# A change to a kernel

A Trainium2 kernel in raw Bass. Each change is traced through the code before it is run; then its result is given, and at the end why.

## The inputs

From the reference program:

~~~python
kernel_name = 'mk_dlrm_tower_d1_rec_r8_78af04'
~~~

The reference program's inputs, by name, type and shape:

~~~text
dense_ctx: float32 [2048, 16]
ids: int32 [2048, 32]
tbl_0: float32 [1000, 64]
tbl_1: float32 [1000, 64]
tbl_2: float32 [12500, 64]
tbl_3: float32 [125000, 64]
tbl_4: float32 [1250, 64]
tbl_5: float32 [125000, 64]
tbl_6: float32 [125000, 64]
tbl_7: float32 [12500, 64]
tbl_8: float32 [1000, 64]
tbl_9: float32 [1250, 64]
tbl_10: float32 [12500, 64]
tbl_11: float32 [12500, 64]
tbl_12: float32 [1250, 64]
tbl_13: float32 [12500, 64]
tbl_14: float32 [1000, 64]
tbl_15: float32 [12500, 64]
tbl_16: float32 [1250, 64]
tbl_17: float32 [1250, 64]
tbl_18: float32 [1000, 64]
tbl_19: float32 [1000, 64]
tbl_20: float32 [1250, 64]
tbl_21: float32 [12500, 64]
tbl_22: float32 [1000, 64]
tbl_23: float32 [1000, 64]
tbl_24: float32 [1250, 64]
tbl_25: float32 [1250, 64]
tbl_26: float32 [12500, 64]
tbl_27: float32 [1000, 64]
tbl_28: float32 [1000, 64]
tbl_29: float32 [1250, 64]
tbl_30: float32 [1000, 64]
tbl_31: float32 [1000, 64]
W_top1: float32 [512, 512]
b_top1: float32 [512]
W_top2: float32 [512, 256]
b_top2: float32 [256]
W_top3: float32 [256, 1]
L0_rec_kernel: float32 [64, 496, 64]
~~~

## The kernel

This version passes the check below.

~~~python
import numpy as np
import concourse.bass as bass
from concourse import mybir
from contextlib import ExitStack
F32 = mybir.dt.float32
F32R = mybir.dt.float32r
U32 = mybir.dt.uint32
ALU = mybir.AluOpType
ACT = mybir.ActivationFunctionType
B = 2048
F = 32
D = 64
H = D // 2
N1, N2 = 512, 256
CTX = 16
NB = 256
NCH = B // NB
BT = NB // 128
GF = 4
NG = F // GF
NP = F // 2
KCOLS = F * (F - 1) // 2 * D
KPIECE = 1024
NPIECE = KCOLS // KPIECE
NZ = 4
XR, PR, UR, ER, SR, WR = 3, 6, 4, 4, 2, 2
LAG = 5
FOLD_EVERY = 2
SELW = 64
LEAVES = (4, 3, 2, 1)
FC = 512
def owner_columns():
    at, col = {}, 0
    for i in range(F):
        for g in [i // GF] + list(range(i // GF)):
            n = min(GF, i - GF * g)
            at[i, g] = (col, n)
            col += 2 * n * H
    return at
class Event:
    def __init__(self, kind, pair, leaf):
        self.kind, self.pair, self.leaf = kind, pair, leaf
        self.owners = {"cross": [(0, 0, 4), (1, 1, 4)], "inner": [(0, 0, 2), (1, 1, 3)],
                       "single": [(0, 1, 1)]}[kind]
def event_plan():
    events = []
    for g in range(NG):
        a, b = 2 * g, 2 * g + 1
        cross = [[Event("cross", m, leaf) for leaf in range(g)] for m in (a, b)]
        inner, single = Event("inner", b, g), Event("single", a, g)
        if g == NG - 1:
            events += cross[0] + [single] + cross[1] + [inner]
        elif g == 5:
            events += cross[0] + [inner, single] + cross[1]
        else:
            events += cross[0] + cross[1] + [inner, single]
    d, inner_slot = 0, {}
    for ev in events:
        if ev.kind != "single":
            ev.slot = d
            d += 1
            if ev.kind == "inner":
                inner_slot[ev.leaf] = ev.slot
    for ev in events:
        if ev.kind == "single":
            ev.slot = inner_slot[ev.leaf]
    assert d == NZ * 16
    return events, inner_slot
EVENTS, INNER_SLOT = event_plan()
NE = len(EVENTS)
NBATCH = NE // 2
SLOTS = NZ * 16
def z_place(slot, owner, k):
    return slot // 16, 32 * (2 * (slot % 2) + owner) + 4 * (slot // 2 % 8) + k
Z_LAST = [max(n // 2 for n, ev in enumerate(EVENTS) if ev.slot // 16 == z) for z in range(NZ)]
assert all(EVENTS[2 * b + 2].slot // 16 == z + 1 for z, b in enumerate(Z_LAST[:-1]))
PREFETCH = [("U", 0, 58), ("U", 1, 60), ("U", 2, 65), ("Q", 0, 66), ("Q", 1, 68)]
PREPS = [("U", 3, 0), ("U", 4, 2), ("U", 5, 3), ("Q", 2, 4)]
for _g in range(3, NG):
    PREPS += [("U", 2 * _g, _g * (_g - 1)), ("U", 2 * _g + 1, _g * (_g - 1) + 2), ("Q", _g, _g * (_g - 1) + 4)]
NPREP = len(PREFETCH) + len(PREPS)
ORDER = {(k, n): i for i, (k, n, _) in enumerate(PREFETCH + PREPS)}
SPLITS = {m: e - 2 for k, m, e in PREPS if k == "U" and m > 3}
SPLITS_NEXT = {0: 56, 1: 58, 2: 63, 3: 70}
MLP_AT = [7, 9, 11, 13, 15, 17, 19]
WEIGHTS_AT = [1, 3, 8, 10, 12, 14]
M1, M2 = N1 // 128, N2 // 128
NMLP = M1 + M2 + 1
FOLDED = [b for b in range(NBATCH) if b % FOLD_EVERY == FOLD_EVERY - 1
          and all(ev.kind == "cross" for ev in EVENTS[2 * b:2 * b + 2])]
NFOLD = len(FOLDED)
LAST_EVENT = {m: max(n for n, ev in enumerate(EVENTS) if ev.pair == m) for m in range(NP)}
LAST_LEAF = {g: max(n for n, ev in enumerate(EVENTS) if ev.leaf == g) for g in range(NG)}
FIRST_EVENT = {m: min(n for n, ev in enumerate(EVENTS) if ev.pair == m) for m in range(NP)}
FIRST_LEAF = {g: min(n for n, ev in enumerate(EVENTS) if ev.leaf == g) for g in range(NG)}
KAT = owner_columns()
def pieces_needed(e):
    end = max(KAT[2 * ev.pair + f, ev.leaf][0] + KAT[2 * ev.pair + f, ev.leaf][1] * H + 128
              for ev in EVENTS[:e + 1] for _, f, _ in ev.owners)
    return min(NPIECE, -(-end // KPIECE))
def pieces_at(e):
    before = 0 if e < 0 else pieces_needed(min(e + 3, NE - 1))
    upto = pieces_needed(min(e + 4, NE - 1)) if e < NE - 1 else NPIECE
    return range(before, upto)
def count(chunk, per_chunk, k):
    return chunk * per_chunk + k
def positive(chunk, per_chunk, k):
    return not isinstance(chunk, int) or count(chunk, per_chunk, k) > 0
def dlrm_tower(nc, dense_t, ids, tables, w1, b1, w2, b2, w3, kmat, ident_in, sel_in, out):
    ids_v = ids.rearrange("(c t p) f -> c p t f", t=BT, p=128)
    dense_v = dense_t.rearrange("f (c b) -> c f b", b=NB)
    out_v = out.rearrange("(c b) o -> c o b", b=NB)
    ctx = ExitStack()
    with ctx:
        def sb(name, shape, dt=F32):
            return ctx.enter_context(nc.sbuf_tensor(name, shape, dt))
        def sem(name):
            return ctx.enter_context(nc.semaphore(name))
        split_k = sb("split_k", [128, KCOLS], F32R)
        leaf_q = sb("leaf_q", [128, NG, 2 * NB])
        emb_hl = sb("emb_hl", [128, UR, 2, NB], F32R)
        emb_lh = sb("emb_lh", [128, UR, 2, NB], F32R)
        rows_hl = sb("rows_hl", [128, 2, BT, 2, 2 * D])
        rows = sb("rows", [128, ER, BT, GF, D])
        prod = sb("prod", [128, PR, 2, 2, NB])
        zs = sb("zs", [128, NZ, NB])
        spare = sb("spare", [128, SR * KPIECE])
        weights = spare[:, 0:WR * NZ * 128].rearrange("p (r k n) -> p r k n", r=WR, k=NZ)
        h1 = spare[:, WR * NZ * 128:].rearrange("p (m b) -> p m b", m=M1)
        sel = sb("sel", [128, len(LEAVES), SELW])
        ident = sb("ident", [128, 128])
        ids_sb = sb("ids_sb", [128, BT, F], U32)
        b1_sb = sb("b1_sb", [128, M1])
        b2_sb = sb("b2_sb", [128, M2])
        w3_sb = sb("w3_sb", [128, M2])
        h2 = zs[:, 0:M2, :]
        y_row = h1[0:1, 0, :]
        tiles = [ctx.enter_context(nc.psum_tensor(f"tile{i}", [128, 2 * FC], F32)) for i in range(XR)]
        zacc = ctx.enter_context(nc.psum_tensor("zacc", [128, FC], F32))
        misc = ctx.enter_context(nc.psum_tensor("misc", [128, FC], F32))
        consts_in = sem("consts_in")
        weights_in = [sem(f"weights_in{i}") for i in range(WR)]
        ids_in = sem("ids_in")
        slot_free = sem("slot_free")
        block_free = sem("block_free")
        row_ready = sem("row_ready")
        gathered = [sem(f"gathered{i}") for i in range(ER)]
        staged = [sem(f"staged{i}") for i in range(SR)]
        k_high = sem("k_high")
        k_low = sem("k_low")
        high_made = sem("high_made")
        low_made = sem("low_made")
        prep_filled = sem("prep_filled")
        prep_kept = sem("prep_kept")
        swapped = [sem(f"swapped{i}") for i in range(UR)]
        tile_done = sem("tile_done")
        mult_done = sem("mult_done")
        folded = sem("folded")
        selected = sem("selected")
        z_kept = sem("z_kept")
        dense_in = sem("dense_in")
        mlp_filled = sem("mlp_filled")
        mlp_kept = sem("mlp_kept")
        out_stored = sem("out_stored")
        block = ctx.enter_context(nc.Block())
        def staging(p):
            return spare[:, (p % SR) * KPIECE:(p % SR + 1) * KPIECE]
        @block.gpsimd
        def _(pool):
            def load_ids(c):
                pool.dma_start(ids_sb[:], ids_v[c]).then_inc(ids_in, 16)
                pool.wait_ge(ids_in, count(c, 16, 16))
            def gather(c, g):
                prev, pg = (c, g - ER) if g >= ER else (c - 1, g - ER + NG)
                if positive(prev, NP, 2 * pg + 2):
                    pool.wait_ge(low_made, count(prev, NP, 2 * pg + 2))
                if positive(prev, NPREP, ORDER["Q", pg] + 1):
                    pool.wait_ge(prep_filled, count(prev, NPREP, ORDER["Q", pg] + 1))
                pool.sem_inc(slot_free, 1)
                for f in range(GF):
                    for t in range(BT):
                        field = GF * g + f
                        pool.indirect_dma_start(
                            rows[:, g % ER, t, f, :], None, tables[field],
                            bass.IndirectOffsetOnAxis(ap=ids_sb[:, t, field:field + 1], axis=0),
                        ).then_inc(gathered[g % ER], 16)
            def chunk(c, last):
                for g in range(2, NG):
                    gather(c, g)
                if not last:
                    for g in range(NG - ER, NG):
                        pool.wait_ge(gathered[g % ER], count(c, 2 * GF * BT * 16, 2 * GF * BT * 16))
                    load_ids(c + 1)
                    gather(c + 1, 0)
                    gather(c + 1, 1)
            load_ids(0)
            gather(0, 0)
            gather(0, 1)
            chunk(0, False)
            with pool.Fori(1, NCH - 1) as c:
                chunk(c, False)
            chunk(NCH - 1, True)
        @block.sync
        def _(sp):
            def stage(p):
                if positive(0, 0, p - SR + 1):
                    sp.wait_ge(k_low, count(0, 0, p - SR + 1))
                src = kmat[:, p * KPIECE:(p + 1) * KPIECE]
                sp.dma_start(staging(p)[0:D], src).then_inc(staged[p % SR], 16)
                sp.dma_start(staging(p)[D:2 * D], src).then_inc(staged[p % SR], 16)
            def swap(c, m):
                sp.wait_ge(prep_kept, count(c, NPREP, ORDER["U", m] + 1))
                s = m % UR
                sp.dma_start(emb_lh[0:D, s].bitcast(F32), emb_hl[D:2 * D, s].bitcast(F32)).then_inc(swapped[s], 16)
                sp.dma_start(emb_lh[D:2 * D, s].bitcast(F32), emb_hl[0:D, s].bitcast(F32)).then_inc(swapped[s], 16)
            def load_dense(c, z):
                sp.wait_ge(z_kept, count(c, NZ, z + 1))
                sp.sem_inc(block_free, 1)
                for g, slot in INNER_SLOT.items():
                    if slot // 16 == z:
                        row = z_place(slot, 0, 3)[1]
                        sp.dma_start(zs[row:row + 33:32, z, :], dense_v[c, 2 * g:2 * g + 2, :]).then_inc(dense_in, 16)
            def load_weights(c, step):
                if step >= WR:
                    sp.wait_ge(mlp_filled, count(c, NMLP, step - WR + 1))
                src = w1[step] if step < M1 else w2[step - M1]
                sp.dma_start(weights[:, step % WR], src).then_inc(weights_in[step % WR], 16)
            def store(c):
                sp.wait_ge(mlp_kept, count(c, NMLP, NMLP))
                sp.sem_inc(row_ready, 1)
                sp.dma_start(out_v[c], y_row).then_inc(out_stored, 16)
            def chunk(c, first, last):
                for e in range(NE):
                    if first:
                        for p in pieces_at(e):
                            if p + SR < NPIECE:
                                stage(p + SR)
                    for kind, m, at in PREPS:
                        if kind == "U" and at == e:
                            swap(c, m)
                    for kind, m, at in PREFETCH:
                        if kind == "U" and at == e and not last:
                            swap(c + 1, m)
                    for z in range(NZ):
                        if e == 2 * Z_LAST[z] + LAG:
                            load_dense(c, z)
                        if e == 2 * Z_LAST[z] + LAG - NE and not first:
                            load_dense(c - 1, z)
                    if e in WEIGHTS_AT and not first:
                        load_weights(c - 1, WEIGHTS_AT.index(e))
                    if e == MLP_AT[-1] and not first:
                        store(c - 1)
            for p in range(SR):
                stage(p)
            sp.dma_start(ident[:], ident_in).then_inc(consts_in, 16)
            sp.dma_start(sel[:], sel_in).then_inc(consts_in, 16)
            sp.dma_start(b1_sb[:], b1).then_inc(consts_in, 16)
            sp.dma_start(b2_sb[:], b2).then_inc(consts_in, 16)
            sp.dma_start(w3_sb[:], w3).then_inc(consts_in, 16)
            for p in pieces_at(-1):
                if p + SR < NPIECE:
                    stage(p + SR)
            for m in range(3):
                swap(0, m)
            chunk(0, True, False)
            sp.wait_ge(k_low, NPIECE)
            with sp.Fori(1, NCH - 1) as c:
                chunk(c, False, False)
            chunk(NCH - 1, False, True)
            load_dense(NCH - 1, NZ - 1)
            for step in range(M1 + M2):
                load_weights(NCH - 1, step)
            store(NCH - 1)
            sp.wait_ge(out_stored, 16 * NCH)
        @block.scalar
        def _(act):
            def k_high_part(p):
                act.wait_ge(staged[p % SR], 32 * (p // SR + 1))
                nc.scalar.copy(split_k[:, p * KPIECE:(p + 1) * KPIECE], staging(p)).then_inc(k_high, 1)
            def high_part(c, m):
                g = m // 2
                act.wait_ge(gathered[g % ER], count(c, 2 * GF * BT * 16, (g // ER + 1) * GF * BT * 16))
                prev, pm = (c, m - 2) if m >= 2 else (c - 1, m - 2 + NP)
                if positive(prev, NPREP, ORDER["U", pm] + 1):
                    act.wait_ge(prep_filled, count(prev, NPREP, ORDER["U", pm] + 1))
                f = GF // 2 * (m % 2)
                nc.scalar.copy(rows_hl[:, m % 2, :, :, 0:D].bitcast(F32R),
                               rows[:, g % ER, :, f:f + 2, :]).then_inc(high_made, 1)
            def keep_prep(c, kind, n):
                act.wait_ge(prep_filled, count(c, NPREP, ORDER[kind, n] + 1))
                if kind == "U":
                    prev, pm = (c, n - UR) if n >= UR else (c - 1, n - UR + NP)
                    if positive(prev, NE, LAST_EVENT[pm] + 1):
                        act.wait_ge(tile_done, count(prev, NE, LAST_EVENT[pm] + 1))
                    nc.scalar.copy(emb_hl[:, n % UR].rearrange("p f b -> p (f b)"), misc[:, :]).then_inc(prep_kept, 1)
                else:
                    if positive(c - 1, NE, LAST_LEAF[n] + 1):
                        act.wait_ge(mult_done, count(c - 1, NE, LAST_LEAF[n] + 1))
                    nc.scalar.copy(leaf_q[:, n], misc[:, :]).then_inc(prep_kept, 1)
            def keep_z(c, z):
                act.wait_ge(selected, count(c, NBATCH, Z_LAST[z] + 1))
                if positive(c, NMLP, 0):
                    act.wait_ge(mlp_filled, count(c, NMLP, 0))
                nc.scalar.copy(zs[:, z, :], zacc[:, 0:NB]).then_inc(z_kept, 1)
            def keep_mlp(c, step):
                act.wait_ge(mlp_filled, count(c, NMLP, step + 1))
                if step < M1:
                    if step == 0:
                        if positive(c, 16, 0):
                            act.wait_ge(out_stored, count(c, 16, 0))
                    nc.scalar.activation(h1[:, step, :], misc[:, 0:NB], ACT.Relu,
                                         bias=b1_sb[:, step:step + 1]).then_inc(mlp_kept, 1)
                elif step < M1 + M2:
                    k = step - M1
                    nc.scalar.activation(h2[:, k, :], misc[:, 0:NB], ACT.Relu,
                                         bias=b2_sb[:, k:k + 1]).then_inc(mlp_kept, 1)
                else:
                    nc.scalar.copy(y_row, misc[0:1, 0:NB]).then_inc(mlp_kept, 1)
            def chunk(c, first, last):
                for e in range(NE):
                    for m, at in SPLITS.items():
                        if at == e:
                            high_part(c, m)
                    for m, at in SPLITS_NEXT.items():
                        if at == e and not last:
                            high_part(c + 1, m)
                    if first:
                        for p in pieces_at(e):
                            k_high_part(p)
                    for z in range(NZ):
                        if e == 2 * Z_LAST[z] + LAG:
                            keep_z(c, z)
                        if e == 2 * Z_LAST[z] + LAG - NE and not first:
                            keep_z(c - 1, z)
                    for kind, n, at in PREPS:
                        if at == e:
                            keep_prep(c, kind, n)
                    for kind, n, at in PREFETCH:
                        if at == e and not last:
                            keep_prep(c + 1, kind, n)
                    if e in MLP_AT and not first:
                        keep_mlp(c - 1, MLP_AT.index(e))
            for p in pieces_at(-1):
                k_high_part(p)
            high_part(0, 0)
            high_part(0, 1)
            keep_prep(0, "U", 0)
            high_part(0, 2)
            keep_prep(0, "U", 1)
            keep_prep(0, "U", 2)
            keep_prep(0, "Q", 0)
            high_part(0, 3)
            keep_prep(0, "Q", 1)
            act.wait_ge(consts_in, 16 * 5)
            chunk(0, True, False)
            with act.Fori(1, NCH - 1) as c:
                chunk(c, False, False)
            chunk(NCH - 1, False, True)
            keep_z(NCH - 1, NZ - 1)
            for step in range(NMLP):
                keep_mlp(NCH - 1, step)
        @block.vector
        def _(dve):
            def k_low_part(p):
                dve.wait_ge(k_high, p + 1)
                part = split_k[D:2 * D, p * KPIECE:(p + 1) * KPIECE]
                nc.vector.tensor_tensor(part, staging(p)[D:2 * D], part.bitcast(F32),
                                        ALU.subtract).then_inc(k_low, 1)
            def low_part(c, m):
                dve.wait_ge(high_made, count(c, NP, m + 1))
                f = GF // 2 * (m % 2)
                nc.vector.tensor_tensor(rows_hl[:, m % 2, :, :, D:2 * D], rows[:, m // 2 % ER, :, f:f + 2, :],
                                        rows_hl[:, m % 2, :, :, 0:D], ALU.subtract).then_inc(low_made, 1)
            def multiply(c, e):
                ev = EVENTS[e]
                n = len(ev.owners)
                if e == FIRST_LEAF[ev.leaf]:
                    dve.wait_ge(prep_kept, count(c, NPREP, ORDER["Q", ev.leaf] + 1))
                if positive(c, NBATCH, (e - PR) // 2 + 1):
                    dve.wait_ge(selected, count(c, NBATCH, (e - PR) // 2 + 1))
                dve.wait_ge(tile_done, count(c, NE, e + 1))
                leaf = leaf_q[:, ev.leaf:ev.leaf + 1, :]
                nc.vector.tensor_tensor(
                    prod[:, e % PR, 0:n].rearrange("p o h b -> p o (h b)"),
                    tiles[e % XR][:, 0:n * FC].rearrange("p (o x) -> p o x", o=n),
                    leaf.to_broadcast([128, n, 2 * NB]) if n > 1 else leaf,
                    ALU.mult).then_inc(mult_done, 1)
            def fold(c, b):
                dve.wait_ge(mult_done, count(c, NE, 2 * b + 2))
                s = 2 * b % PR
                nc.vector.tensor_tensor(prod[:, s:s + 2, :, 0], prod[:, s:s + 2, :, 0], prod[:, s:s + 2, :, 1],
                                        ALU.add).then_inc(folded, 1)
            def chunk(c, first, last):
                for e in range(NE):
                    multiply(c, e)
                    if e // 2 in FOLDED and e % 2:
                        fold(c, e // 2)
                    for m, at in SPLITS.items():
                        if at == e:
                            low_part(c, m)
                    for m, at in SPLITS_NEXT.items():
                        if at == e and not last:
                            low_part(c + 1, m)
                    if first:
                        for p in pieces_at(e):
                            k_low_part(p)
            for p in pieces_at(-1):
                k_low_part(p)
            for m in range(4):
                low_part(0, m)
            chunk(0, True, False)
            with dve.Fori(1, NCH - 1) as c:
                chunk(c, False, False)
            chunk(NCH - 1, False, True)
        @block.tensor
        def _(pe):
            def bilinear(c, e, first):
                ev = EVENTS[e]
                if e == FIRST_EVENT[ev.pair] or ev.kind == "single":
                    pe.wait_ge(prep_kept, count(c, NPREP, ORDER["U", ev.pair] + 1))
                    if positive(c, 32 * NP // UR, 32 * (ev.pair // UR + 1)):
                        pe.wait_ge(swapped[ev.pair % UR], count(c, 32 * NP // UR, 32 * (ev.pair // UR + 1)))
                if first:
                    pe.wait_ge(k_low, pieces_needed(e))
                if positive(c, NE, e - XR + 1):
                    pe.wait_ge(mult_done, count(c, NE, e - XR + 1))
                for o, f, _ in ev.owners:
                    col, n = KAT[2 * ev.pair + f, ev.leaf]
                    for half in range(2):
                        at = col + half * n * H
                        dst = tiles[e % XR][:, o * FC + half * NB:o * FC + (half + 1) * NB]
                        nc.tensor.matmul(dst, split_k[:, at:at + 128], emb_hl[:, ev.pair % UR, f, :],
                                         start=True, stop=False)
                        last = nc.tensor.matmul(dst, split_k[:, at:at + 128], emb_lh[:, ev.pair % UR, f, :],
                                                start=False, stop=True)
                last.then_inc(tile_done, 1)
            def select(c, b):
                pair = [2 * b, 2 * b + 1]
                z = EVENTS[pair[0]].slot // 16
                pe.wait_ge(mult_done, count(c, NE, 2 * b + 2))
                if b == (Z_LAST[z - 1] + 1 if z else 0):
                    if positive(c, NZ, z):
                        pe.wait_ge(z_kept, count(c, NZ, z))
                halves = 2
                if b in FOLDED:
                    halves = 1
                    pe.wait_ge(folded, count(c, NFOLD, FOLDED.index(b) + 1))
                todo = []
                for half in range(halves):
                    for e in pair:
                        ev = EVENTS[e]
                        for o, _, live in ev.owners:
                            todo.append((half, e, o, live))
                for half, e, o, live in todo:
                    ev = EVENTS[e]
                    strip = z_place(ev.slot, o, 0)[1] // 32
                    row = 4 * (ev.slot // 2 % 8) + (2 if ev.kind == "single" else 0)
                    use = [(n, h, oo) for n, x in enumerate(EVENTS) for h in range(1 if n // 2 in FOLDED else 2) for oo, _, _ in x.owners
                           if x.slot // 16 == z and z_place(x.slot, oo, 0)[1] // 32 == strip]
                    key = lambda t: (t[0] // 2, t[1], t[0], t[2])
                    first, final = min(use, key=key), max(use, key=key)
                    last = nc.tensor.matmul(
                        zacc[32 * strip:32 * strip + 32, 0:NB],
                        sel[:, LEAVES.index(live), 32 - row:64 - row], prod[:, e % PR, o, half, :],
                        start=(e, half, o) == first, stop=(e, half, o) == final)
                last.then_inc(selected, 1)
            def prepare(c, kind, n):
                if positive(c, NPREP, ORDER[kind, n]):
                    pe.wait_ge(prep_kept, count(c, NPREP, ORDER[kind, n]))
                if kind == "U":
                    pe.wait_ge(low_made, count(c, NP, n + 1))
                    for f in range(2):
                        for t in range(BT):
                            at = f * NB + t * 128
                            last = nc.tensor.transpose(misc[:, at:at + 128], rows_hl[:, n % 2, t, f, :], ident[:])
                else:
                    pe.wait_ge(gathered[n % ER], count(c, 2 * GF * BT * 16, (n // ER + 1) * GF * BT * 16))
                    for half in range(2):
                        for t in range(BT):
                            at = half * NB + t * 128
                            last = nc.tensor.transpose(misc[:, at:at + 128],
                                                       rows[:, n % ER, t].rearrange("p f d -> p (f d)")[:, half::2],
                                                       ident[:])
                last.then_inc(prep_filled, 1)
            def perceptron(c, step):
                if positive(c, NMLP, step):
                    pe.wait_ge(mlp_kept, count(c, NMLP, step))
                if step < M1 + M2:
                    uses = (M1 + M2) // WR
                    pe.wait_ge(weights_in[step % WR], count(c, 16 * uses, 16 * (step // WR + 1)))
                if step < M1:
                    if step == 0:
                        pe.wait_ge(z_kept, count(c, NZ, NZ))
                        pe.wait_ge(dense_in, count(c, 16 * NG, 16 * NG))
                    for z in range(NZ):
                        last = nc.tensor.matmul(misc[:, 0:NB], weights[:, step % WR, z, :],
                                                zs[:, z, :], start=(z == 0), stop=(z == NZ - 1))
                elif step < M1 + M2:
                    for k in range(M1):
                        last = nc.tensor.matmul(misc[:, 0:NB], weights[:, step % WR, k, :],
                                                h1[:, k, :], start=(k == 0), stop=(k == M1 - 1))
                else:
                    for k in range(M2):
                        last = nc.tensor.matmul(misc[0:1, 0:NB], w3_sb[:, k:k + 1], h2[:, k, :],
                                                start=(k == 0), stop=(k == M2 - 1))
                last.then_inc(mlp_filled, 1)
            def chunk(c, first, last):
                for e in range(NE):
                    bilinear(c, e, first)
                    if e % 2 and e >= LAG:
                        select(c, (e - LAG) // 2)
                    elif e % 2 and not first:
                        select(c - 1, (e - LAG) // 2 + NBATCH)
                    for kind, n, at in PREPS:
                        if at == e:
                            if not first:
                                before = sum(x < e for x in MLP_AT)
                                if positive(c - 1, NMLP, before):
                                    pe.wait_ge(mlp_kept, count(c - 1, NMLP, before))
                            prepare(c, kind, n)
                    for kind, n, at in PREFETCH:
                        if at == e and not last:
                            prepare(c + 1, kind, n)
                    if e in MLP_AT and not first:
                        before = len(PREFETCH) + sum(x <= e for _, _, x in PREPS)
                        if positive(c, NPREP, before):
                            pe.wait_ge(prep_kept, count(c, NPREP, before))
                        perceptron(c - 1, MLP_AT.index(e))
            pe.wait_ge(consts_in, 16 * 5)
            for kind, n, _ in PREFETCH:
                prepare(0, kind, n)
            chunk(0, True, False)
            with pe.Fori(1, NCH - 1) as c:
                chunk(c, False, False)
            chunk(NCH - 1, False, True)
            for b in range(NBATCH - LAG // 2, NBATCH):
                select(NCH - 1, b)
            for step in range(NMLP):
                perceptron(NCH - 1, step)
def layouts():
    def pair_number(j, i):
        return j * (2 * F - j - 1) // 2 + i - j - 1
    col_n, col_e = np.zeros(KCOLS, np.int64), np.zeros(KCOLS, np.int64)
    for (i, g), (col, n) in KAT.items():
        for half in range(2):
            for k in range(n):
                at = col + (half * n + k) * H
                col_n[at:at + H] = pair_number(GF * g + k, i)
                col_e[at:at + H] = 2 * np.arange(H) + half
    w1_row = np.full((128, NZ), -1, np.int64)
    for ev in EVENTS:
        for o, f, live in ev.owners:
            for k in range(live):
                z, row = z_place(ev.slot, o, k + (2 if ev.kind == "single" else 0))
                w1_row[row, z] = pair_number(GF * ev.leaf + k, 2 * ev.pair + f)
    for g, slot in INNER_SLOT.items():
        for o in range(2):
            z, row = z_place(slot, o, 3)
            w1_row[row, z] = F * (F - 1) // 2 + 2 * g + o
    assert sorted(w1_row.ravel()) == list(range(N1))
    sel = np.zeros((128, len(LEAVES), SELW), np.float32)
    for n, live in enumerate(LEAVES):
        for p in range(live * H):
            sel[p, n, 32 + p // H] = 1.0
    return col_n, col_e, w1_row, sel
def kernel(**inputs):
    import concourse.bacc as _bacc
    from concourse.bass_utils import run_bass_kernel_spmd as _run
    col_n, col_e, w1_row, sel = layouts()
    get = lambda name: np.asarray(inputs[name])
    arrays = {
        "dense_t": np.ascontiguousarray(get("dense_ctx").T),
        "ids": np.ascontiguousarray(get("ids")),
        "w1": np.ascontiguousarray(get("W_top1")[w1_row].reshape(128, NZ, M1, 128).transpose(2, 0, 1, 3)),
        "b1": np.ascontiguousarray(get("b_top1").reshape(M1, 128).T),
        "w2": np.ascontiguousarray(get("W_top2").reshape(M1, 128, M2, 128).transpose(2, 1, 0, 3)),
        "b2": np.ascontiguousarray(get("b_top2").reshape(M2, 128).T),
        "w3": np.ascontiguousarray(get("W_top3").reshape(M2, 128).T),
        "kmat": np.ascontiguousarray(get("L0_rec_kernel")[:, col_n, col_e]),
        "ident": np.eye(128, dtype=np.float32),
        "sel": sel,
    }
    for f in range(F):
        arrays[f"tbl_{f}"] = np.ascontiguousarray(get(f"tbl_{f}"))
    nc = _bacc.Bacc("TRN2", target_bir_lowering=False, num_devices=1)
    aps = {}
    for name, a in arrays.items():
        dt = U32 if name == "ids" else mybir.dt.from_np(a.dtype)
        aps[name] = nc.dram_tensor("in_" + name, a.shape, dt, kind="ExternalInput").ap()
    arrays["ids"] = arrays["ids"].view(np.uint32)
    out = nc.dram_tensor("out", (B, 1), F32, kind="ExternalOutput").ap()
    dlrm_tower(nc, aps["dense_t"], aps["ids"], [aps[f"tbl_{f}"] for f in range(F)], aps["w1"], aps["b1"],
               aps["w2"], aps["b2"], aps["w3"], aps["kmat"], aps["ident"], aps["sel"], out)
    r = _run(nc, [{"in_" + name: a for name, a in arrays.items()}], core_ids=[0])
    return r.results[0]["out"]
~~~

## The check

Each version is built for the chip and then run in the instruction-level simulator with its race detector on. The run must end, and the outputs must be finite and agree with the reference within bounds. A version can fail by a data race, a semaphore race, a deadlock, NaN or inf, wrong values, a read of memory that it has not written, or a refusal by the build. The simulator fills memory that was never written with NaN and refuses most reads of bytes that still belong to an earlier tile. The race detector takes semaphore waits and drains, with what follows from them, as order. Queue order serves between TensorE's matmuls and transposes, except in the row-tile case below; on another engine it does not order a compute instruction's write after an earlier compute instruction's read, whatever the distance. It also counts as data races, when nothing orders them, two engines on one PSUM bank and 32-partition quadrant, reads included; two matmuls from different row tiles of one tiling mode into one bank and quadrant; and two Pool instructions in which different Q7 cores both read or both write the same 16 partitions, the cores being counted from each operand's start partition. A wait on an engine's compute instruction covers its earlier compute instructions. Most reads of SBUF or PSUM bytes last written under another tensor's name are refused, padding included.

## Change 1, to the kernel above

~~~diff
--- before.py
+++ after.py
@@ -22,10 +22,11 @@
 KCOLS = F * (F - 1) // 2 * D
 KPIECE = 1024
 NPIECE = KCOLS // KPIECE
+POOL_PIECES = range(14, 25)
 NZ = 4
 XR, PR, UR, ER, SR, WR = 3, 6, 4, 4, 2, 2
 LAG = 5
-FOLD_EVERY = 2
+FOLD_EVERY = 3
 SELW = 64
 LEAVES = (4, 3, 2, 1)
 FC = 512
@@ -83,10 +84,11 @@
 SPLITS = {m: e - 2 for k, m, e in PREPS if k == "U" and m > 3}
 SPLITS_NEXT = {0: 56, 1: 58, 2: 63, 3: 70}
 MLP_AT = [7, 9, 11, 13, 15, 17, 19]
+TAIL_WEIGHTS_AT = 50
 WEIGHTS_AT = [1, 3, 8, 10, 12, 14]
 M1, M2 = N1 // 128, N2 // 128
 NMLP = M1 + M2 + 1
-FOLDED = [b for b in range(NBATCH) if b % FOLD_EVERY == FOLD_EVERY - 1
+FOLDED = [b for b in range(NBATCH - LAG // 2) if b % FOLD_EVERY == FOLD_EVERY - 1
           and all(ev.kind == "cross" for ev in EVENTS[2 * b:2 * b + 2])]
 NFOLD = len(FOLDED)
 LAST_EVENT = {m: max(n for n, ev in enumerate(EVENTS) if ev.pair == m) for m in range(NP)}
@@ -102,6 +104,8 @@
     before = 0 if e < 0 else pieces_needed(min(e + 3, NE - 1))
     upto = pieces_needed(min(e + 4, NE - 1)) if e < NE - 1 else NPIECE
     return range(before, upto)
+def pool_pieces(n):
+    return sum(p < n for p in POOL_PIECES)
 def count(chunk, per_chunk, k):
     return chunk * per_chunk + k
 def positive(chunk, per_chunk, k):
@@ -148,6 +152,7 @@
         staged = [sem(f"staged{i}") for i in range(SR)]
         k_high = sem("k_high")
         k_low = sem("k_low")
+        k_low_pool = sem("k_low_pool")
         high_made = sem("high_made")
         low_made = sem("low_made")
         prep_filled = sem("prep_filled")
@@ -159,12 +164,20 @@
         selected = sem("selected")
         z_kept = sem("z_kept")
         dense_in = sem("dense_in")
+        tail_weights_in = sem("tail_weights_in")
         mlp_filled = sem("mlp_filled")
         mlp_kept = sem("mlp_kept")
         out_stored = sem("out_stored")
         block = ctx.enter_context(nc.Block())
         def staging(p):
             return spare[:, (p % SR) * KPIECE:(p % SR + 1) * KPIECE]
+        def tail_bank(step):
+            return [tiles[0][:, 0:FC], tiles[0][:, FC:], tiles[1][:, 0:FC], tiles[1][:, FC:],
+                    misc[:, :], zacc[:, :], tiles[2][:, 0:FC]][step]
+        def tail_weights(step):
+            place = rows[:, step].rearrange("p t f d -> p (t f d)") if step < ER \
+                else rows_hl[:, step - ER].rearrange("p t f d -> p (t f d)")
+            return place.rearrange("p (k n) -> p k n", k=NZ)
         @block.gpsimd
         def _(pool):
             def load_ids(c):
@@ -184,9 +197,20 @@
                             rows[:, g % ER, t, f, :], None, tables[field],
                             bass.IndirectOffsetOnAxis(ap=ids_sb[:, t, field:field + 1], axis=0),
                         ).then_inc(gathered[g % ER], 16)
-            def chunk(c, last):
+            def k_low_part(p):
+                pool.wait_ge(k_high, p + 1)
+                part = split_k[D:2 * D, p * KPIECE:(p + 1) * KPIECE]
+                nc.gpsimd.tensor_tensor(part, staging(p)[D:2 * D], part.bitcast(F32),
+                                        ALU.subtract).then_inc(k_low_pool, 1)
+            def chunk(c, first, last):
                 for g in range(2, NG):
                     gather(c, g)
+                if first:
+                    for g in range(NG - ER, NG):
+                        pool.wait_ge(gathered[g % ER], 2 * GF * BT * 16)
+                    for p in POOL_PIECES:
+                        k_low_part(p)
+                    pool.wait_ge(k_low_pool, len(POOL_PIECES))
                 if not last:
                     for g in range(NG - ER, NG):
                         pool.wait_ge(gathered[g % ER], count(c, 2 * GF * BT * 16, 2 * GF * BT * 16))
@@ -196,15 +220,18 @@
             load_ids(0)
             gather(0, 0)
             gather(0, 1)
-            chunk(0, False)
+            chunk(0, True, False)
             with pool.Fori(1, NCH - 1) as c:
-                chunk(c, False)
-            chunk(NCH - 1, True)
+                chunk(c, False, False)
+            chunk(NCH - 1, False, True)
         @block.sync
         def _(sp):
             def stage(p):
-                if positive(0, 0, p - SR + 1):
-                    sp.wait_ge(k_low, count(0, 0, p - SR + 1))
+                before = p - SR
+                if before in POOL_PIECES:
+                    sp.wait_ge(k_low_pool, pool_pieces(before + 1))
+                elif before >= 0:
+                    sp.wait_ge(k_low, before + 1 - pool_pieces(before + 1))
                 src = kmat[:, p * KPIECE:(p + 1) * KPIECE]
                 sp.dma_start(staging(p)[0:D], src).then_inc(staged[p % SR], 16)
                 sp.dma_start(staging(p)[D:2 * D], src).then_inc(staged[p % SR], 16)
@@ -246,6 +273,11 @@
                             load_dense(c, z)
                         if e == 2 * Z_LAST[z] + LAG - NE and not first:
                             load_dense(c - 1, z)
+                    if e == TAIL_WEIGHTS_AT and last:
+                        sp.wait_ge(prep_filled, count(c, NPREP, NPREP))
+                        for step in range(M1 + M2):
+                            src = w1[step] if step < M1 else w2[step - M1]
+                            sp.dma_start(tail_weights(step), src).then_inc(tail_weights_in, 16)
                     if e in WEIGHTS_AT and not first:
                         load_weights(c - 1, WEIGHTS_AT.index(e))
                     if e == MLP_AT[-1] and not first:
@@ -263,13 +295,11 @@
             for m in range(3):
                 swap(0, m)
             chunk(0, True, False)
-            sp.wait_ge(k_low, NPIECE)
+            sp.wait_ge(k_low, NPIECE - len(POOL_PIECES))
             with sp.Fori(1, NCH - 1) as c:
                 chunk(c, False, False)
             chunk(NCH - 1, False, True)
             load_dense(NCH - 1, NZ - 1)
-            for step in range(M1 + M2):
-                load_weights(NCH - 1, step)
             store(NCH - 1)
             sp.wait_ge(out_stored, 16 * NCH)
         @block.scalar
@@ -302,20 +332,20 @@
                 if positive(c, NMLP, 0):
                     act.wait_ge(mlp_filled, count(c, NMLP, 0))
                 nc.scalar.copy(zs[:, z, :], zacc[:, 0:NB]).then_inc(z_kept, 1)
-            def keep_mlp(c, step):
+            def keep_mlp(c, step, bank):
                 act.wait_ge(mlp_filled, count(c, NMLP, step + 1))
                 if step < M1:
                     if step == 0:
                         if positive(c, 16, 0):
                             act.wait_ge(out_stored, count(c, 16, 0))
-                    nc.scalar.activation(h1[:, step, :], misc[:, 0:NB], ACT.Relu,
+                    nc.scalar.activation(h1[:, step, :], bank[:, 0:NB], ACT.Relu,
                                          bias=b1_sb[:, step:step + 1]).then_inc(mlp_kept, 1)
                 elif step < M1 + M2:
                     k = step - M1
-                    nc.scalar.activation(h2[:, k, :], misc[:, 0:NB], ACT.Relu,
+                    nc.scalar.activation(h2[:, k, :], bank[:, 0:NB], ACT.Relu,
                                          bias=b2_sb[:, k:k + 1]).then_inc(mlp_kept, 1)
                 else:
-                    nc.scalar.copy(y_row, misc[0:1, 0:NB]).then_inc(mlp_kept, 1)
+                    nc.scalar.copy(y_row, bank[0:1, 0:NB]).then_inc(mlp_kept, 1)
             def chunk(c, first, last):
                 for e in range(NE):
                     for m, at in SPLITS.items():
@@ -339,7 +369,7 @@
                         if at == e and not last:
                             keep_prep(c + 1, kind, n)
                     if e in MLP_AT and not first:
-                        keep_mlp(c - 1, MLP_AT.index(e))
+                        keep_mlp(c - 1, MLP_AT.index(e), misc[:, :])
             for p in pieces_at(-1):
                 k_high_part(p)
             high_part(0, 0)
@@ -358,7 +388,7 @@
             chunk(NCH - 1, False, True)
             keep_z(NCH - 1, NZ - 1)
             for step in range(NMLP):
-                keep_mlp(NCH - 1, step)
+                keep_mlp(NCH - 1, step, tail_bank(step))
         @block.vector
         def _(dve):
             def k_low_part(p):
@@ -393,7 +423,7 @@
             def chunk(c, first, last):
                 for e in range(NE):
                     multiply(c, e)
-                    if e // 2 in FOLDED and e % 2:
+                    if e // 2 in FOLDED and e % 2 and not first:
                         fold(c, e // 2)
                     for m, at in SPLITS.items():
                         if at == e:
@@ -403,7 +433,8 @@
                             low_part(c + 1, m)
                     if first:
                         for p in pieces_at(e):
-                            k_low_part(p)
+                            if p not in POOL_PIECES:
+                                k_low_part(p)
             for p in pieces_at(-1):
                 k_low_part(p)
             for m in range(4):
@@ -421,7 +452,10 @@
                     if positive(c, 32 * NP // UR, 32 * (ev.pair // UR + 1)):
                         pe.wait_ge(swapped[ev.pair % UR], count(c, 32 * NP // UR, 32 * (ev.pair // UR + 1)))
                 if first:
-                    pe.wait_ge(k_low, pieces_needed(e))
+                    n = pool_pieces(pieces_needed(e))
+                    pe.wait_ge(k_low, pieces_needed(e) - n)
+                    if n:
+                        pe.wait_ge(k_low_pool, n)
                 if positive(c, NE, e - XR + 1):
                     pe.wait_ge(mult_done, count(c, NE, e - XR + 1))
                 for o, f, _ in ev.owners:
@@ -434,7 +468,7 @@
                         last = nc.tensor.matmul(dst, split_k[:, at:at + 128], emb_lh[:, ev.pair % UR, f, :],
                                                 start=False, stop=True)
                 last.then_inc(tile_done, 1)
-            def select(c, b):
+            def select(c, b, folds=True):
                 pair = [2 * b, 2 * b + 1]
                 z = EVENTS[pair[0]].slot // 16
                 pe.wait_ge(mult_done, count(c, NE, 2 * b + 2))
@@ -442,9 +476,9 @@
                     if positive(c, NZ, z):
                         pe.wait_ge(z_kept, count(c, NZ, z))
                 halves = 2
-                if b in FOLDED:
+                if b in FOLDED and folds:
                     halves = 1
-                    pe.wait_ge(folded, count(c, NFOLD, FOLDED.index(b) + 1))
+                    pe.wait_ge(folded, count(c - 1, NFOLD, FOLDED.index(b) + 1))
                 todo = []
                 for half in range(halves):
                     for e in pair:
@@ -455,7 +489,7 @@
                     ev = EVENTS[e]
                     strip = z_place(ev.slot, o, 0)[1] // 32
                     row = 4 * (ev.slot // 2 % 8) + (2 if ev.kind == "single" else 0)
-                    use = [(n, h, oo) for n, x in enumerate(EVENTS) for h in range(1 if n // 2 in FOLDED else 2) for oo, _, _ in x.owners
+                    use = [(n, h, oo) for n, x in enumerate(EVENTS) for h in range(1 if n // 2 in FOLDED and folds else 2) for oo, _, _ in x.owners
                            if x.slot // 16 == z and z_place(x.slot, oo, 0)[1] // 32 == strip]
                     key = lambda t: (t[0] // 2, t[1], t[0], t[2])
                     first, final = min(use, key=key), max(use, key=key)
@@ -508,7 +542,7 @@
                 for e in range(NE):
                     bilinear(c, e, first)
                     if e % 2 and e >= LAG:
-                        select(c, (e - LAG) // 2)
+                        select(c, (e - LAG) // 2, not first)
                     elif e % 2 and not first:
                         select(c - 1, (e - LAG) // 2 + NBATCH)
                     for kind, n, at in PREPS:
@@ -533,10 +567,38 @@
             with pe.Fori(1, NCH - 1) as c:
                 chunk(c, False, False)
             chunk(NCH - 1, False, True)
-            for b in range(NBATCH - LAG // 2, NBATCH):
-                select(NCH - 1, b)
-            for step in range(NMLP):
-                perceptron(NCH - 1, step)
+            c, z = NCH - 1, NZ - 1
+            def first_layer(step, blocks):
+                for k in blocks:
+                    last = nc.tensor.matmul(tail_bank(step)[:, 0:NB], tail_weights(step)[:, k, :], zs[:, k, :],
+                                            start=(k == 0), stop=(k == z))
+                return last
+            for b in range(NBATCH - LAG // 2, NBATCH - 1):
+                select(c, b)
+            pe.wait_ge(tail_weights_in, 16 * (M1 + M2))
+            pe.wait_ge(z_kept, count(c, NZ, z))
+            pe.wait_ge(dense_in, count(c, 16 * NG, 16 * sum(slot // 16 < z for slot in INNER_SLOT.values())))
+            pe.wait_ge(mult_done, count(c, NE, NE - 2))
+            first_layer(0, range(z))
+            first_layer(1, range(z))
+            select(c, NBATCH - 1)
+            first_layer(2, range(z))
+            first_layer(3, range(z))
+            pe.wait_ge(z_kept, count(c, NZ, NZ))
+            pe.wait_ge(dense_in, count(c, 16 * NG, 16 * NG))
+            for step in range(M1):
+                first_layer(step, [z]).then_inc(mlp_filled, 1)
+            for step in range(M1, M1 + M2):
+                for k in range(M1):
+                    pe.wait_ge(mlp_kept, count(c, NMLP, k + 1))
+                    last = nc.tensor.matmul(tail_bank(step)[:, 0:NB], tail_weights(step)[:, k, :], h1[:, k, :],
+                                            start=(k == 0), stop=(k == M1 - 1))
+                last.then_inc(mlp_filled, 1)
+            for k in range(M2):
+                pe.wait_ge(mlp_kept, count(c, NMLP, M1 + k + 1))
+                last = nc.tensor.matmul(tail_bank(NMLP - 1)[0:1, 0:NB], w3_sb[:, k:k + 1], h2[:, k, :],
+                                        start=(k == 0), stop=(k == M2 - 1))
+            last.then_inc(mlp_filled, 1)
 def layouts():
     def pair_number(j, i):
         return j * (2 * F - j - 1) // 2 + i - j - 1
~~~

### Trace

**Step 1. The hunks in order.**
- Constants: `POOL_PIECES = range(14, 25)` (11 pieces), `FOLD_EVERY` 2 to 3, `TAIL_WEIGHTS_AT = 50`, `FOLDED` limited to batches 0..33, and `pool_pieces`.
- Semaphores `k_low_pool` and `tail_weights_in`.
- `tail_bank` maps seven steps to halves of `tiles[0..2]`, `misc` and `zacc`. `tail_weights` maps six steps to `rows` and `rows_hl`.
- Pool: `k_low_part` for 11 pieces after chunk 0's gathers, writing `split_k[64:128]`.
- SP: `stage` waits on one of two semaphores, tail weights load at e=50 of the last chunk, the final `k_low` wait becomes 20, and the tail `load_weights` calls go.
- ACT: `keep_mlp` takes a bank.
- DVE: no fold in chunk 0, and Pool pieces are skipped.
- PE: split `k_low` wait, `folds` flag, `folded` counted from `c - 1`, and a rewritten tail.

**Step 2. Event and piece numbers.** Group g has 2g+2 events and starts at g(g+1), so NE = 72 and NBATCH = 36. KCOLS = 31744 and NPIECE = 31. Owner i starts at column 32·i·(i−1). Piece 14 begins at column 14336, inside owner 21, group 5 (events 30..41). At event 56, owner 29, leaf 0 ends at 26048+128+128 = 26304, so `pieces_needed(56)` = 26. Pieces up to 25 are therefore high-split by e=52.

**Step 3. Can the Pool pieces deadlock?** Pool reaches them after `gather(0, 7)`, which waits for `low_made` 8 and the filling of Q3 (e=10). PE at e=10 needs about 5 pieces, all from DVE. Pool piece p then waits only for `k_high` p+1. ACT's `k_high_part(p)` needs `staged`. `stage(16)` waits `k_low_pool` 1, and `stage(25)` waits 10 (pieces 14..23). Each points to an earlier piece. The tight place is ACT at e=56: `high_part(1, 0)` needs `gather(1, 0)`, which follows Pool piece 24. That piece needs `k_high` 25, issued by ACT at e ≤ 52, before e=56. There is no cycle.

**Step 4. Do the counts agree?** `stage(15)`: before=13, `k_low` ≥ 14, and DVE makes 0..13. `stage(27)`: before=25, 26−11 = 15, and DVE has made 14+1. The final wait is 31−11 = 20. PE waits both parts. Each semaphore has one incrementing engine, so no mixed increments can satisfy a wait.

**Step 5. Is the Pool work ordered and legal?** Operands are SBUF only, all starting at partition 64, so the cores match between pieces and nothing crosses cores. Each piece has its own columns. Staging bytes reach Pool through `staged`, then ACT, then `k_high`. The slot is reused only after `k_low_pool`. Gathers finish first through `pool.wait_ge(gathered[g % ER], 2 * GF * BT * 16)`, and later Pool work follows `pool.wait_ge(k_low_pool, len(POOL_PIECES))`. The Trainium skill's GPSIMD page says consecutive Pool instructions are no barrier between cores; these waits on both sides supply it. Whether the builder takes an F32R output on Pool is not printed; the same instruction with that dtype is used on DVE, which leaves a small doubt. `weights` later overlays staging slot 0: `stage(26)` already waited for all 11 Pool pieces, and 20 `k_low` covers piece 30.

**Step 6. Do the folds match?** DVE folds when `not first`, and PE passes `folds = not first`. The wait is `count(c - 1, NFOLD, ...)`, which is zero-based for chunk 1. Carried selects use batches 34 and 35 with the default `folds=True`. Neither is in `FOLDED`, so a chunk-0 tail read in chunk 1 waits for no fold. Could start or stop flags shift? `first` always has half 0 of the lowest batch, and `final` for batches 34 and 35 depends only on the highest batch, so the flags stay consistent. A fold's read of `prod` slots 4 and 5 precedes the multiply three batches later through `folded`, then `selected`. That path orders the write after the read.

**Step 7. Tail weights into `rows` and `rows_hl`.** Sizes are 2·4·64 = 512 and 2·2·128 = 512 floats, which equal 4·128. SP waits for `prep_filled` 8·24 = 192. The last prep, Q7, is at e=46, before 50, and its swaps were issued at 42 and 44, so SP does not block itself. PE's fill of Q7 follows all transposes, and U15's `low_made` wait covers all DVE low parts and, through `high_made`, ACT's reads. The gathers were awaited by PE. No later gather exists in the last chunk. Both tensors are read under their own names.

**Step 8. Tail banks.** Events 69, 70 and 71 use tiles 0, 1 and 2. Before `first_layer(0)`, PE waits `mult_done` for 70 events, so event 69 has left tile 0. DVE may still read tiles 1 and 2, which are other banks. `select(c, 35)` waits for 72, after which layers 2 and 3 use tile 1. Each half is 512 fp32, one bank, so the four open accumulation groups do not clear each other's bits; the Trainium skill's PSUM page limits that clearing to one bank and quadrants. Then k=3 continues with `start=False`.

**Step 9. Partial `zs` reads.** `z_kept` 3 of 4 covers z 0..2. `INNER_SLOT` is 0, 3, 8, 15, 24, 30, 48, 63: six are below 48, so the wait is 7·128+96. Could z=3 increments meet that wait early? `load_dense(7, 3)` needs `z_kept` 4, which needs `select(7, 35)`, issued by PE after this wait. So they cannot.

**Step 10. Later layers.** Step 4 writes `misc`. Its last reader, ACT's `keep_prep` of Q7, precedes the awaited `mlp_kept` on ACT. Step 5 writes `zacc` after `z_kept` 4. Step 6 uses tile 2, free since 72. Each h1 block k waits `mlp_kept` k+1, and each h2 block waits 5 then 6. ACT overwrites `zs[:, 0:2]` with h2 only after `mlp_filled` for step 4, past all first-layer reads. `y_row` overwrites h1 after step 6 is filled. PE increments `mlp_filled` 4+2+1 = 7 times, and ACT ends with `mlp_kept` 56, which `store` awaits.

**Step 11. Weighing.** No fault was found. The riskiest new access is the weight load over `rows` and `rows_hl`, closed by `sp.wait_ge(prep_filled, count(c, NPREP, NPREP))`. Next is the early first layer in tile 0, closed by the `NE - 2` wait. The residual doubt is the Pool's F32R subtract. The forecast is that the version passes.

Verdict before the run: it passes the check (chance of passing: 87 in 100).

### Result

The version passed the check.

## Why change 1 passed

A near version failed with a data race:

~~~text
RaceCondition: Serialization hazard (Pool instruction with Q7 core 4 reading SBUF partitions 64-79 then Pool instruction with Q7 core 0 reading SBUF partitions 64-79): the earlier instruction completes at semaphore $110 >= 256 and engine Pool has only waited for $110 >= 128 when the current instruction issues; two Q7 cores both reading, or both writing, the same 16 SBUF partitions at the same time can corrupt data and hang the Pool engine (seen on trn2 hardware). Make the Pool engine wait for the earlier instruction's completion before it issues the current one.
Earlier instruction:
[cut]
~~~

From that version to this one:

~~~diff
--- before.py
+++ after.py
@@ -207,6 +207,9 @@
                     gather(c, g)
                 if first:
+                    for g in range(NG - ER, NG):
+                        pool.wait_ge(gathered[g % ER], 2 * GF * BT * 16)
                     for p in POOL_PIECES:
                         k_low_part(p)
+                    pool.wait_ge(k_low_pool, len(POOL_PIECES))
                 if not last:
                     for g in range(NG - ER, NG):
~~~

The easiest place to break was the Pool queue, where chunk 0's gathers are followed by `k_low_part(p)`. Settled rule: a Pool compute instruction counts its Q7 cores from the operand's start partition. `staging(p)[D:2 * D]` starts at 64, so core 0 reads partitions 64-79. The earlier gathers read `ids_sb[:, t, field:field + 1]` from partition 0, so there core 4 reads 64-79. The message gives the other half of the rule: two cores reading the same 16 partitions need a completion wait between the instructions.

The near version lacked it. Its message says the earlier instruction completes at 256 while Pool had waited for 128 only. 256 is `2 * GF * BT * 16`, the two gathers of one `rows` slot in chunk 0; the 128 is the first of them, likely reached through `low_made`. The earlier instruction's text is cut, so it is likely a gather of groups 4 to 7.

The added loop `pool.wait_ge(gathered[g % ER], 2 * GF * BT * 16)` over groups 4 to 7 orders all chunk 0 gathers before the first piece. `pool.wait_ge(k_low_pool, len(POOL_PIECES))` orders the pieces before chunk 1's gathers; removing that line alone was not run. The simulator pass does not show the chip is free of other hazards.

The trace in hindsight. Step 5 decided it, by naming the waits on both sides of the Pool pieces. Its "nothing crosses cores" is false where the gathers meet the pieces: core 4 of a gather and core 0 of a piece both read partitions 64-79. The step credited the waits to the page's missing barrier between Pool instructions and did not derive that pair. Step 11 put the weight load over `rows` and `rows_hl` first; the near version broke on Pool instead. The other recounted figures hold: 26 pieces at event 56, six dense loads below slot 48, `prep_filled` 192 and `mlp_kept` 56. The pass settles the open doubt of step 5: the build accepts the F32R subtract on Pool.

To carry over. When a change puts a Pool compute instruction with operands starting at partition 64 beside Pool gathers whose index operand starts at 0, count the cores per operand and look for completion waits both before and after the new work.
